# A change to a kernel

A Trainium2 kernel in raw Bass. Each change is traced through the code before it is run; then its result is given, and at the end why.

## The inputs

The reference program's inputs, by name, type and shape:

~~~text
L0_attn_x: float32 [2, 4096, 512]
L0_attn_Wq: float32 [512, 512]
L0_attn_Wk: float32 [512, 512]
L0_attn_Wv: float32 [512, 512]
L0_attn_Wa: float32 [512, 16]
L0_attn_ba: float32 [16]
L0_attn_Wb: float32 [512, 16]
L0_attn_bb: float32 [16]
L0_attn_Wg: float32 [512, 512]
L0_attn_Wo: float32 [512, 512]
L0_attn_g_norm: float32 [512]
L0_ffn_slot_init: float32 [64, 512]
L0_ffn_slot_scale: float32 [64, 1]
L0_ffn_w1: float32 [256, 1024]
L0_ffn_b1: float32 [256]
L0_ffn_w2: float32 [64, 256]
L0_ffn_b2: float32 [64]
L0_ffn_gru_wih: float32 [1536, 512]
L0_ffn_gru_whh: float32 [1536, 512]
L0_ffn_gru_bih: float32 [1536]
L0_ffn_gru_bhh: float32 [1536]
L0_ffn_wv: float32 [512, 512]
L0_ffn_bv: float32 [512]
L0_ffn_wo: float32 [512, 512]
L0_ffn_bo: float32 [512]
L0_ffn_tau: float32 [1]
~~~

## The kernel

This version passes the check below. Parts that the changes do not touch are left out, as marked.

~~~python
import numpy as np
import concourse.bass as bass
from concourse import mybir
from concourse.alu_op_type import AluOpType as ALU
from contextlib import ExitStack
f32 = mybir.dt.float32
i32 = mybir.dt.int32
ACT = mybir.ActivationFunctionType
AX = mybir.AxisListType
B, T, D = 2, 4096, 512
H, HD = 16, 32
NS, HID = 64, 256
P = 128
KC = D // P
NT = T // P
CH = 32
NC = P // CH
BIG = -3.0e38
def build(nc, x, Wq, Wk, Wv, Wa, ba, Wb, bb, Wg, Wo, g_norm, slot_init, slot_scale, w1, b1, w2, b2,
          wih, whh, bih, bhh, wv, bv, wo, bo, tau, out):
    ctx = ExitStack()
    with ctx:
# ... lines 23 to 36 left out
        WK = 4 * D + 2 * H
        W_K, W_Q, W_G, W_AB, W_V = 0, D, 2 * D, 3 * D, 3 * D + 2 * H
# ... lines 39 to 48 left out
        before = sb("before", P)
        upto = sb("upto", P)
        after = sb("after", P)
# ... lines 52 to 78 left out
        dm = [sb(f"dm{b}", H * (HD + 1)) for b in range(B)]
        E = [sb(f"E{b}", D) for b in range(B)]
        uw = [sb(f"uw{b}", 2 * D) for b in range(B)]
# ... lines 82 to 85 left out
        pk = [sb(f"pk{b}", 2 * D) for b in range(B)]
# ... lines 87 to 96 left out
        glx = sb("glx", NC * B * H)
# ... lines 98 to 100 left out
        def bc(col):
            return col.unsqueeze(2).to_broadcast([P, H, HD])
        def allheads(mask):
            return mask.unsqueeze(1).to_broadcast([P, H, HD])
        SMALL = {}
        at = 0
        for name, n in [("stats", 6), ("mv", 2), ("vs", 1), ("rstd", 1), ("nm", 1), ("nmr", 1),
# ... lines 108 to 110 left out
            SMALL[name] = (at, n)
            at += n
# ... lines 113 to 147 left out
        T = {name: sem2(name) for name in "gram_ps uw_ps nn pt qg uw ql".split()}
# ... lines 149 to 152 left out
        gq_turn, y1_turn = sem2("gq_turn"), sem2("y1_turn")
# ... lines 154 to 176 left out
        y_at = [banks(3, 2), banks(6, 2)]
# ... lines 178 to 182 left out
        gq_at = [[banks(6, 1), banks(5, 1)], [banks(2, 1), banks(5, 1)]]
# ... lines 184 to 218 left out
        wih_region = [(kqT[0], 2), (kqT[1], 2), (qg[0], 2), (qg[1], 2), (uw[0], 2), (uw[1], 2)]
# ... lines 220 to 241 left out
        wvn = [pk[k // 2][:, (k % 2) * D:(k % 2 + 1) * D] for k in range(KC)]
# ... lines 243 to 259 left out
        x2_mid = whole(kqT[0]) + whole(kqT[1]) + whole(qg[0]) + whole(qg[1]) + whole(uw[0]) + whole(uw[1])
# ... lines 261 to 263 left out
        at_all = [vk[0][:, 0:2 * D], vk[1][:, 0:2 * D], pk[0], pk[1]]
# ... lines 265 to 270 left out
        def mid(e, m):
            o_pe, o_act, o_dve = 9 * m, 8 * m, 9 * m
            if e is nc.tensor:
                mm, tr = nc.tensor.matmul, nc.tensor.transpose
                def turn(h):
# ... lines 276 to 278 left out
                def gate_product(dst, j, c, n):
                    for k in range(KC):
                        if j == 0 and k % 2 == 0:
                            e.wait_ge(mid_act, o_act + 1 + k // 2)
                        last = mm(dst, giT[:, k * P:(k + 1) * P], wihT_at(k, j)[:, c:c + n], start=(k == 0), stop=(k == KC - 1))
                    last.then_inc(mid_pe, 1)
                def value(k):
                    return mm(Bk[1][:, :], hTT[:, k * P:(k + 1) * P], voT_at(k), start=(k == 0), stop=(k == KC - 1))
                e.wait_ge(mid_dve, o_dve + 1)
                turn(0)
                e.wait_ge(mid_dve, o_dve + 2)
                turn(1)
# ... lines 291 to 298 left out
                turn(0)
# ... lines 300 to 302 left out
                turn(1)
# ... lines 304 to 324 left out
        def _(sp):
# ... lines 326 to 342 left out
            def load_rest(part):
                if part == 0:
                    for e in range(2):
                        load(pk[e][:, :].rearrange("p (k n) -> p k n", k=2),
# ... lines 347 to 359 left out
            def load_weights():
                wk = w_all[:, :].rearrange("p (k n) -> p k n", k=KC)
                for at, n, w in ((W_K, D, Wk), (W_V, D, Wv), (W_Q, D, Wq), (W_G, D, Wg), (W_AB, H, Wa), (W_AB + H, H, Wb)):
                    loadw(wk[:, :, at:at + n], w.rearrange("(k p) n -> p k n", p=P))
# ... lines 364 to 410 left out
            def since(sem_, value):
                if not isinstance(value, int) or value > 0:
                    sp.wait_ge(sem_, value)
# ... lines 414 to 466 left out
            def drain_loads():
                for b in range(B):
                    sp.wait_ge(y1_turn[b], 2 * NC * NT)
                for g in range(3):
                    at_load(g)
                for b in range(B):
                    sp.wait_ge(ch_ps[b], NC * NT)
# ... lines 474 to 629 left out
        def _(pe):
            mm, tr = nc.tensor.matmul, nc.tensor.transpose
# ... lines 632 to 650 left out
            def gh_part(r):
                pe.wait_ge(wt_ev, HSJ + 2 + r)
                for k in range(KC):
                    last = mm(gh_at, hsT[:, k * P:(k + 1) * P], whh_ring[r % 2][:, k * P:(k + 1) * P],
                              start=(k == 0), stop=(k == KC - 1))
                last.then_inc(gh_ps, 1)
            def value_part(k):
# ... lines 658 to 662 left out
                for e in range(KC):
                    last = mm(vo_at, wvn[e][:, k * P:(k + 1) * P], woT_at(e), start=(e == 0), stop=(e == KC - 1))
                last.then_inc(vo_ps, 1)
            def value_bias():
                pe.wait_ge(set_dve, 2)
                pe.wait_ge(vo_ev, KC)
                for e in range(KC):
                    last = mm(vo_at, bvx[:, e * P:(e + 1) * P], woT_at(e), start=(e == 0), stop=(e == KC - 1))
# ... lines 671 to 685 left out
            def route_hidden(n):
                for b in range(B):
                    pe.wait_ge(S["rxnT"], both(n, b))
                    for j2 in range(2):
                        for k in range(KC):
                            last = mm(ST[b][:, j2 * P:(j2 + 1) * P], w1T[:, k * HID + j2 * P:k * HID + (j2 + 1) * P],
                                      xnT[b][:, k * P:(k + 1) * P], start=(k == 0), stop=(k == KC - 1))
                    last.then_inc(S["h_ps"], 1)
            def route_logits(n):
                for b in range(B):
# ... lines 696 to 698 left out
                    for j2 in range(2):
                        last = mm(lgr_at[b], hT[b][:, j2 * P:(j2 + 1) * P], w2T[:, j2 * NS:(j2 + 1) * NS],
                                  start=(j2 == 0), stop=(j2 == 1))
                    last.then_inc(S["lg_ps"], 1)
            def route_slots(n):
                for b in range(B):
                    pe.wait_ge(S["al"], both(n, b))
                    mm(A[0][b * NS:(b + 1) * NS, :], alpha[:, b * NS:(b + 1) * NS], rx[n % 4][b][:, :],
                       start=(n == 1), stop=True, skip_group_check=True).then_inc(sl_ps, 1)
# ... lines 708 to 714 left out
            mm(A[0][:, :], aT_in[0:NS, :], hs[0:NS, :], start=True, stop=True).then_inc(set_pe, 1)
# ... lines 716 to 740 left out
            mm(Bk[1][:, 0:1], sums[:, :], ones[:, 0:1], start=True, stop=True).then_inc(last_sums, 1)
            mid(pe, 0)
            def q32(t, r, col, n):
                return t[CH * r:CH * (r + 1), col:col + n]
            def eight(t):
                return t.rearrange("p (h e) -> p h e", h=H // 2)
            def since(sem_, value):
                if not isinstance(value, int) or value > 0:
                    pe.wait_ge(sem_, value)
# ... lines 750 to 755 left out
            def ffn(n):
                pe.wait_ge(at_in, 16 * n)
                free((n - 2, (S["x2"], both(n - 2, 0))), (n - 1, (S["qn"], both(n - 1, 1))))
                free((n - 2, (T["uw"][1], nth(n - 2, 1))), (n - 1, (S["va"], both(n - 1, 1))))
                for b in range(B):
                    mm(ffn_at[b], aT_in[b * NS:(b + 1) * NS, :], sv[b * NS:(b + 1) * NS, :], start=True, stop=True)\
# ... lines 762 to 769 left out
            def project(b, at, n, dst, ks):
                for k in ks:
                    last = mm(dst, xnT[b][:, k * P:(k + 1) * P], w_all[:, k * WK + at:k * WK + at + n],
# ... lines 773 to 812 left out
            def proj_g(n, b, part):
# ... lines 814 to 819 left out
                for k in range(KC):
                    at = k * WK + W_G + part * P
                    last = mm(g_at[b][:, part * P:(part + 1) * P], w_all[:, at:at + P], xnT[b][:, k * P:(k + 1) * P],
# ... lines 823 to 825 left out
            def cum(n):
                pe.wait_ge(S["la"], n)
                free((n - 1, (T["uw"][1], nth(n - 1, 0))), (n, (S["kn"], both(n, 1))))
                for k, mask in enumerate((before, upto, after)):
                    mm(cum_at[:, 2 * k * H:2 * (k + 1) * H], mask[:, :], gla[:, :], start=(k == 0), stop=False, skip_group_check=True)
                for hq in range(NC):
                    last = mm(q32(cum_at, hq, 6 * H, 2 * H), ones[:, 0:HD], glx[:, hq * 2 * H:(hq + 1) * 2 * H],
                              start=False, stop=True, skip_group_check=True)
                last.then_inc(S["cum_ps"], 1)
            def dec(n, b):
# ... lines 836 to 840 left out
                mm(dec_at[b], after[:, :], dr[b][:, :], start=True, stop=True).then_inc(S["dec_ps"], 1)
            def gram(n, b, piece):
                part = piece // 2
                if piece == 0:
                    pe.wait_ge(S["kt"], both(n, b))
                    pe.wait_ge(S["qt"], both(n, b))
                    if b == 0:
                        free((n - 1, (T["uw"][0], nth(n - 1, 0))), (n, (S["kn"], both(n, 0))))
                    else:
                        free((n, (S["e4"], n)))
                if piece == 2:
                    if b == 0:
                        free((n - 2, (S["top"], both(n - 2 + NT, 1))), (n - 1, (T["qg"][0], nth(n - 1, 0))))
                    else:
                        free((n - 1, (S["ysq"], both(n - 1, 0))), (n, (S["va"], both(n, 0))))
                for h in range(piece * NC, (piece + 1) * NC):
                    at = (h - part * H // 2) * 2 * HD
                    for c in range(NC):
                        last = mm(q32(gram_at[b][part], c, at, 2 * HD), q32(kqT[b], c, h * 2 * HD, HD),
                                  q32(kqT[b], c, h * 2 * HD, 2 * HD), start=True, stop=True)
                if piece % 2 == 1:
                    last.then_inc(T["gram_ps"][b], 1)
            def apply_uw(n, b, piece):
                part = piece // 2
                if piece == 0:
                    pe.wait_ge(e_in[b], 16 * n)
                    pe.wait_ge(S["va"], both(n, b))
                    pe.wait_ge(S["vb"], both(n, b))
                    pe.wait_ge(S["kp"], both(n, b))
                    if b == 0:
                        free((n + 1, (S["kn"], both(n + 1, 0))), (n - 1, (S["yv"], both(n - 1, 1))))
                    else:
                        free((n + 1, (S["kn"], both(n + 1, 1))), (n - 1, (S["top"], both(n - 1 + NT, 0))))
                if piece == 2:
                    if b == 0:
                        free((n + 1, (S["va"], both(n + 1, 0))), (n - 1, (S["x2"], both(n - 1, 1))))
                    else:
                        free((n, (S["yv"], both(n, 0))))
                for h in range(piece * NC, (piece + 1) * NC):
                    at = (h - part * H // 2) * 2 * HD
                    for c in range(NC):
                        last = mm(q32(uw_at[b][part], c, at, 2 * HD), q32(E[b], c, h * HD, HD),
                                  vk3[b][CH * c:CH * (c + 1), n % 2::2 - n % 2, h, :], start=True, stop=True)
                if piece % 2 == 1:
                    last.then_inc(T["uw_ps"][b], 1)
            def qe_T(n, b, part):
                if part == 0:
                    pe.wait_ge(S["qe"], both(n, b))
                    if b == 0:
                        free((n - 1, (S["rxnT"], both(n - 1 + NT, 1))), (n, (T["pt"][0], nth(n, 1))))
                    else:
                        free((n + 1, (S["draw"], both(n + 1, 0))), (n, (S["gate"], both(n, 0))))
                else:
                    if b == 0:
                        free((n + 1, (S["xnT"], both(n + 1, 0))), (n - 1, (T["qg"][1], nth(n - 1, 1))))
                    else:
                        free((n + 1, (S["draw"], both(n + 1, 1))), (n, (T["qg"][0], nth(n, 1))))
                for k in range(2):
                    hb = 2 * part + k
# ... lines 900 to 907 stand in the diff
                    pe.wait_ge(S["kd"], both(n, b))
                    if part == 0:
                        if b == 0:
                            free((n, (T["uw"][0], nth(n, 1))))
                            free((n + 1, (S["va"], both(n + 1, 1))), (n - 1, (T["uw"][1], nth(n - 1, 1))))
                        else:
                            free((n + 1, (T["pt"][0], nth(n + 1, 1))), (n - 1, (S["top"], both(n - 1 + NT, 1))))
# ... lines 915 to 936 stand in the diff
                    pe.wait_ge(y1_turn[b], 2 * NC * n)
                since(scp[b], NC * (n - 1) + c)
                x = (c + 1) % 2
                for hb in range(KC):
                    for hq in range(NC):
                        at = (hb * NC + c) * 2 * HD
                        last = mm(q32(y_at[b], hq, at, 2 * HD), q32(st[b], hq, x * P + hb * HD, HD), q32(qg[b], hq, at, 2 * HD),
                                  start=False, stop=True, skip_group_check=True)
                last.then_inc(ch_ps[b], 1)
            def y_norm(n, b):
                pe.wait_ge(S["sqs"], both(n, b))
                if b == 0:
                    free((n, (S["ysq"], both(n, 0))))
                else:
                    free((n, (S["ysq"], both(n, 1))))
                mm(ones_at[b], sq[b][:, 0:P], ones[:, 0:1], start=True, stop=True).then_inc(S["ones_ps"], 1)
            def out_proj(n, b, part):
# ... lines 954 to 959 left out
                last = mm(wo_at[b], gate[b][:, part * P:(part + 1) * P], w_out[:, part * D:(part + 1) * D],
# ... lines 961 to 970 left out
            def hidden(n, b, part):
# ... lines 972 to 977 left out
                for k in range(KC):
                    last = mm(h_at[b][:, part * P:(part + 1) * P], w1T[:, k * HID + part * P:k * HID + (part + 1) * P],
# ... lines 980 to 982 left out
            def logits(n, b):
                pe.wait_ge(S["hT"], both(n + NT, b))
                if b == 1:
                    free((n + 1, (T["qg"][0], nth(n + 1, 0))), (n, (S["rxnT"], both(n + NT, 1))))
                for j2 in range(2):
                    last = mm(lg_at[b], hT2[b][:, j2 * P:(j2 + 1) * P], w2T[:, j2 * NS:(j2 + 1) * NS],
                              start=(j2 == 0), stop=(j2 == 1))
                last.then_inc(S["lg_ps"], 1)
            def slots(n):
                pe.wait_ge(S["al"], both(n + NT, 1))
                free((n + 2, (T["pt"][1], nth(n + 2, 0))), (n + 1, (T["uw"][1], nth(n + 1, 0))), (n, (S["top"], both(n + NT, 0))))
                for b in range(B):
                    mm(slot_at[b * NS:(b + 1) * NS, :], alpha[:, b * NS:(b + 1) * NS], rxn[b][:, :], start=True, stop=True).then_inc(S["slot_ps"], 1)
            def alpha_T(n):
                pe.wait_ge(S["al"], both(n + NT, 1))
# ... lines 998 to 1008 stand in the diff
                chain(NT - 3, 0, 0)
                dec(NT - 2, 0)
                gram(NT - 2, 0, 2)
                chain(NT - 3, 0, 1)
                apply_uw(NT - 3, 1, 1)
                qe_T(NT - 3, 1, 0)
                chain(NT - 3, 0, 2)
                cum(NT - 2)
                gram(NT - 2, 0, 3)
                chain(NT - 3, 0, 3)
                dec(NT - 2, 1)
                gram(NT - 2, 1, 0)
                gram(NT - 2, 1, 1)
                gram(NT - 2, 1, 2)
                gram(NT - 2, 1, 3)
                out_proj(NT - 3, 0, 0)
# ... lines 1025 to 1043 stand in the diff
                proj_vb(NT - 2, 1, 0)
                chain(NT - 3, 1, 2)
                proj_vb(NT - 2, 1, 1)
                proj_g(NT - 2, 0, 0)
                chain(NT - 3, 1, 3)
                proj_g(NT - 2, 0, 1)
                proj_g(NT - 2, 1, 0)
                out_proj(NT - 3, 1, 0)
                out_proj(NT - 3, 1, 1)
                out_proj(NT - 3, 1, 2)
                y_norm(NT - 3, 1)
                proj_g(NT - 2, 1, 1)
                out_proj(NT - 3, 1, 3)
                alpha_T(NT - 4)
# ... lines 1058 to 1071 left out
                qe_T(NT - 2, 0, 0)
# ... lines 1073 to 1077 left out
                qe_T(NT - 2, 0, 1)
                logits(NT - 3, 0)
# ... lines 1080 to 1105 left out
                logits(NT - 3, 1)
# ... lines 1107 to 1115 left out
                dec(NT - 1, 1)
                cum(NT - 1)
                chain(NT - 2, 0, 2)
                gram(NT - 1, 0, 3)
                chain(NT - 2, 0, 3)
                gram(NT - 1, 1, 0)
                gram(NT - 1, 1, 1)
                qe_T(NT - 2, 1, 0)
                out_proj(NT - 2, 0, 0)
                gram(NT - 1, 1, 2)
                out_proj(NT - 2, 0, 1)
                y_norm(NT - 2, 0)
                out_proj(NT - 2, 0, 2)
                gram(NT - 1, 1, 3)
# ... lines 1130 to 1145 stand in the diff
                chain(NT - 2, 1, 1)
                proj_g(NT - 1, 0, 1)
                chain(NT - 2, 1, 2)
                proj_g(NT - 1, 1, 0)
                proj_vb(NT - 1, 1, 0)
                proj_vb(NT - 1, 1, 1)
                chain(NT - 2, 1, 3)
                proj_g(NT - 1, 1, 1)
                first_xT(NT, 0)
                proj_g(NT - 1, 0, 2)
                proj_g(NT - 1, 0, 3)
                out_proj(NT - 2, 1, 0)
                y_norm(NT - 2, 1)
                last_xT(NT - 2, 0)
# ... lines 1160 to 1179 left out
                qe_T(NT - 1, 0, 0)
                qe_T(NT - 1, 0, 1)
                logits(NT - 2, 0)
# ... lines 1183 to 1189 left out
                proj_k(NT, 1, 1)
                proj_k(NT, 1, 2)
                proj_q(NT, 1, 0)
                proj_k(NT, 1, 3)
                proj_q(NT, 1, 1)
                apply_uw(NT - 1, 0, 0)
                apply_uw(NT - 1, 0, 1)
                apply_uw(NT - 1, 0, 2)
                apply_uw(NT - 1, 0, 3)
                proj_q(NT, 1, 2)
                apply_gy(NT - 1, 0, 0)
                apply_gy(NT - 1, 0, 1)
                apply_gy(NT - 1, 0, 2)
                apply_gy(NT - 1, 0, 3)
# ... lines 1204 to 1213 stand in the diff
                gram(NT, 0, 1)
                chain(NT - 1, 0, 1)
                chain(NT - 1, 0, 2)
                gram(NT, 0, 2)
                chain(NT - 1, 0, 3)
                apply_uw(NT - 1, 1, 1)
                dec(NT, 1)
                cum(NT)
                gram(NT, 0, 3)
                gram(NT, 1, 0)
                gram(NT, 1, 1)
                gram(NT, 1, 2)
                gram(NT, 1, 3)
                qe_T(NT - 1, 1, 0)
                out_proj(NT - 1, 0, 0)
                qe_T(NT - 1, 1, 1)
# ... lines 1230 to 1240 stand in the diff
                apply_gy(NT - 1, 1, 5)
                apply_gy(NT - 1, 1, 6)
                proj_g(NT, 0, 0)
                apply_gy(NT - 1, 1, 7)
                slots(NT - 2)
                proj_g(NT, 0, 1)
                proj_vb(NT, 1, 0)
                chain(NT - 1, 1, 0)
                proj_g(NT, 1, 0)
                proj_g(NT, 1, 1)
                chain(NT - 1, 1, 1)
                chain(NT - 1, 1, 2)
                proj_g(NT, 0, 2)
                proj_vb(NT, 1, 1)
# ... lines 1255 to 1264 left out
                y_norm(NT - 1, 1)
# ... lines 1266 to 1268 left out
                qe_T(NT, 0, 0)
# ... lines 1270 to 1275 left out
                qe_T(NT, 0, 1)
# ... lines 1277 to 1280 left out
                logits(NT - 1, 0)
                apply_gy(NT, 0, 4)
                apply_gy(NT, 0, 5)
                apply_gy(NT, 0, 6)
                apply_gy(NT, 0, 7)
                qe_T(NT, 1, 0)
                chain(NT, 0, 0)
                apply_uw(NT, 1, 0)
                chain(NT, 0, 1)
                logits(NT - 1, 1)
                chain(NT, 0, 2)
                chain(NT, 0, 3)
                apply_uw(NT, 1, 1)
# ... lines 1294 to 1306 stand in the diff
                apply_gy(NT, 1, 5)
                apply_gy(NT, 1, 6)
                apply_gy(NT, 1, 7)
                slots(NT - 1)
                chain(NT, 1, 0)
                chain(NT, 1, 1)
                chain(NT, 1, 2)
                chain(NT, 1, 3)
                alpha_T(NT - 1)
                out_proj(NT, 1, 0)
                out_proj(NT, 1, 1)
                last_xT(NT, 0)
                y_norm(NT, 1)
# ... lines 1320 to 1323 left out
                logits(NT, 0)
# ... lines 1325 to 1327 left out
                logits(NT, 1)
                slots(NT)
                alpha_T(NT)
            def first_pe():
# ... lines 1332 to 1385 left out
                qe_T(1, 0, 0)
# ... lines 1387 to 1399 left out
                qe_T(1, 0, 1)
# ... lines 1401 to 1421 left out
                qe_T(1, 1, 0)
                gram(2, 0, 1)
                gram(2, 0, 2)
                gram(2, 0, 3)
                chain(1, 0, 1)
                dec(2, 1)
                cum(2)
                chain(1, 0, 2)
                gram(2, 1, 0)
                chain(1, 0, 3)
                apply_gy(1, 1, 0)
                qe_T(1, 1, 1)
                out_proj(1, 0, 0)
                gram(2, 1, 1)
                gram(2, 1, 2)
                out_proj(1, 0, 1)
# ... lines 1438 to 1448 stand in the diff
                ffn(3)
                apply_gy(1, 1, 6)
                apply_gy(1, 1, 7)
                proj_g(2, 0, 0)
                chain(1, 1, 0)
                proj_g(2, 0, 1)
                chain(1, 1, 1)
                proj_g(2, 1, 0)
                proj_vb(2, 1, 0)
                chain(1, 1, 2)
                proj_g(2, 1, 1)
                chain(1, 1, 3)
                proj_g(2, 0, 2)
# ... lines 1462 to 1465 left out
                y_norm(1, 1)
# ... lines 1467 to 1479 left out
                qe_T(2, 0, 0)
# ... lines 1481 to 1486 left out
                logits(1, 0)
                proj_q(3, 0, 0)
                first_xT(3, 1)
                qe_T(2, 0, 1)
# ... lines 1491 to 1517 left out
                logits(1, 1)
# ... lines 1519 to 1533 left out
                y_norm(2, 0)
                qe_T(2, 1, 0)
# ... lines 1536 to 1541 left out
                qe_T(2, 1, 1)
# ... lines 1543 to 1550 left out
                slots(1)
# ... lines 1552 to 1566 left out
                y_norm(2, 1)
# ... lines 1568 to 1590 left out
                logits(2, 0)
                proj_va(4, 1, 0)
                proj_q(4, 0, 3)
                proj_va(4, 1, 1)
                hidden(2, 1, 1)
                proj_k(4, 1, 0)
                proj_q(4, 1, 0)
                qe_T(3, 0, 0)
                proj_k(4, 1, 1)
                proj_q(4, 1, 1)
                proj_k(4, 1, 2)
                proj_k(4, 1, 3)
                apply_uw(3, 0, 0)
                apply_uw(3, 0, 1)
                apply_uw(3, 0, 2)
# ... lines 1606 to 1624 stand in the diff
                chain(3, 0, 1)
                qe_T(3, 1, 0)
                chain(3, 0, 2)
                gram(4, 0, 2)
                chain(3, 0, 3)
                cum(4)
                dec(4, 1)
                gram(4, 0, 3)
                gram(4, 1, 0)
                out_proj(3, 0, 0)
                gram(4, 1, 1)
                out_proj(3, 0, 1)
                gram(4, 1, 2)
                gram(4, 1, 3)
                y_norm(3, 0)
                apply_gy(3, 1, 0)
# ... lines 1641 to 1650 stand in the diff
                apply_gy(3, 1, 6)
                apply_gy(3, 1, 7)
                slots(2)
                chain(3, 1, 0)
                proj_g(4, 0, 0)
                proj_g(4, 0, 1)
                ffn(5)
                chain(3, 1, 1)
                proj_vb(4, 1, 0)
                chain(3, 1, 2)
                chain(3, 1, 3)
                proj_g(4, 1, 0)
                proj_vb(4, 1, 1)
                last_xT(3, 0)
# ... lines 1665 to 1670 left out
                y_norm(3, 1)
# ... lines 1672 to 1689 left out
                qe_T(4, 0, 0)
                hidden(3, 1, 0)
                qe_T(4, 0, 1)
                logits(3, 0)
# ... lines 1694 to 1715 left out
            def step_pe(p, q, r, s):
# ... lines 1717 to 1726 left out
                if s is not None:
                    logits(s, 1)
# ... lines 1729 to 1738 left out
                    chain(r, 0, 3)
                if q is not None:
                    cum(q)
                    dec(q, 1)
                    gram(q, 0, 2)
                    gram(q, 0, 3)
                    gram(q, 1, 0)
                    gram(q, 1, 1)
                if r is not None:
                    qe_T(r, 1, 0)
                    y_norm(r, 0)
                    qe_T(r, 1, 1)
                if q is not None:
                    gram(q, 1, 2)
# ... lines 1753 to 1765 stand in the diff
                    apply_gy(r, 1, 5)
                    apply_gy(r, 1, 6)
                    apply_gy(r, 1, 7)
                if s is not None:
                    slots(s)
                if p is not None:
                    ffn(p)
                if r is not None:
                    chain(r, 1, 0)
                if q is not None:
                    proj_g(q, 0, 0)
                    proj_g(q, 0, 1)
                if r is not None:
                    chain(r, 1, 1)
# ... lines 1780 to 1796 left out
                if r is not None:
                    out_proj(r, 1, 0)
                    out_proj(r, 1, 1)
                    y_norm(r, 1)
# ... lines 1801 to 1819 left out
                if q is not None:
                    qe_T(q, 0, 0)
                    qe_T(q, 0, 1)
# ... lines 1823 to 1829 left out
                if r is not None:
                    logits(r, 0)
# ... lines 1832 to 1863 left out
            mm(lg_at[0][:, 0:1], sums[:, :], ones[:, 0:1], start=True, stop=True).then_inc(last_sums, 1)
            mid(pe, 1)
            for i in range(NT):
                if i % (NT // 4) == 0:
                    pe.wait_ge(at_x[i // (NT // 4)], 16)
                at = i % (NT // 4) * P
                for b in range(B):
                    if i >= 2:
                        pe.wait_ge(S["x1"], both(NT + i - 1, b))
                    mm(f2_bank[i % 2][b][:, :], at_all[i // (NT // 4)][b * NS:(b + 1) * NS, at:at + P], sv[b * NS:(b + 1) * NS, :],
                       start=True, stop=True).then_inc(S["ffn_ps"], 1)
        @block.scalar
        def _(sc):
# ... lines 1877 to 1927 left out
            def since(sem_, value):
                if not isinstance(value, int) or value > 0:
                    sc.wait_ge(sem_, value)
# ... lines 1931 to 1971 left out
            def y_mean(n, b):
                sc.wait_ge(S["ones_ps"], both(n, b))
                since(S["yrs"], both(n - 1, b))
                act(s(b, "yv"), ones_at[b], ACT.Identity, bias=eps[:, 0:1], scale=1.0 / D).then_inc(S["yv"], 1)
            def decay_exp(n):
                sc.wait_ge(S["cum_ps"], n)
                since(S["kp"], both(n - 1, 1))
                since(S["qe"], both(n - 1, 1))
                since(S["qaT"], both(n - 1, 1))
                since(S["kd"], both(n - 1, 1))
                act(e4, cum_at, ACT.Exp).then_inc(S["e4"], 1)
            def dec_exp(n, b):
                sc.wait_ge(S["dec_ps"], both(n, b))
# ... lines 1985 to 1994 stand in the diff
                    .then_inc(T["ql"][b], 1)
            def slot_copy(n):
                if n == NT:
                    return
                sc.wait_ge(S["slot_ps"], both(n, 1))
                since(S["sla"], n - 1)
                act(slt[:, :], slot_at, ACT.Copy).then_inc(S["slc"], 1)
            def y_square(n, b):
                sc.wait_ge(S["y3"], both(n, b))
                since(S["ones_ps"], both(n - 1, b))
                act(heads(sq[b]), heads(y_at[b], 2)[:, :, 0:HD], ACT.Square).then_inc(S["ysq"], 1)
            def last_normal(n, b):
                if n == NT and b == 0:
# ... lines 2008 to 2030 left out
            def last_act():
# ... lines 2032 to 2035 left out
                move_uw(NT - 3, 1, 0)
# ... lines 2037 to 2041 left out
                move_uw(NT - 3, 1, 1)
# ... lines 2043 to 2065 left out
                move_va(NT - 1, 0)
                gates_exp(NT - 1)
                key_square(NT - 1, 1)
                move_va(NT - 1, 1)
                move_uw(NT - 2, 0, 0)
                move_uw(NT - 2, 0, 1)
                gates_ln(NT - 1)
                move_gq(NT - 2, 0, 0)
                move_gq(NT - 2, 0, 1)
                query_square(NT - 1, 1)
                last_exp(NT - 3, 1)
                move_uw(NT - 2, 1, 0)
                dec_exp(NT - 1, 0)
                dec_exp(NT - 1, 1)
# ... lines 2080 to 2087 stand in the diff
                first_normal(NT, 0)
                move_vb(NT - 1, 1)
                y_square(NT - 2, 1)
                last_move(NT - 2, 0)
                y_mean(NT - 2, 1)
                move_xT(NT, 0)
                gate_of(NT - 1, 0)
                last_aT(NT - 3)
                gate_of(NT - 1, 1)
                last_normal(NT - 2, 1)
                last_gelu(NT - 2, 0)
                key_square(NT, 0)
                move_vb(NT, 0)
                last_move(NT - 2, 1)
# ... lines 2102 to 2109 left out
                move_uw(NT - 1, 0, 0)
                move_uw(NT - 1, 0, 1)
# ... lines 2112 to 2118 left out
                move_uw(NT - 1, 1, 0)
# ... lines 2120 to 2123 left out
                move_uw(NT - 1, 1, 1)
# ... lines 2125 to 2137 left out
                move_uw(NT, 0, 0)
                move_uw(NT, 0, 1)
# ... lines 2140 to 2143 left out
                move_uw(NT, 1, 0)
# ... lines 2145 to 2148 left out
                move_uw(NT, 1, 1)
# ... lines 2150 to 2165 left out
            def first_act():
# ... lines 2167 to 2196 left out
                move_uw(1, 0, 0)
                move_uw(1, 0, 1)
# ... lines 2199 to 2203 left out
                move_uw(1, 1, 0)
# ... lines 2205 to 2208 left out
                move_uw(1, 1, 1)
# ... lines 2210 to 2233 left out
                move_uw(2, 0, 0)
                key_square(3, 1)
                move_uw(2, 0, 1)
# ... lines 2237 to 2241 left out
                move_uw(2, 1, 0)
# ... lines 2243 to 2247 left out
                move_uw(2, 1, 1)
# ... lines 2249 to 2275 left out
                move_uw(3, 0, 0)
                move_uw(3, 0, 1)
# ... lines 2278 to 2282 left out
                move_uw(3, 1, 0)
# ... lines 2284 to 2288 left out
                move_uw(3, 1, 1)
# ... lines 2290 to 2311 left out
                move_uw(4, 0, 0)
                move_va(5, 1)
                last_gelu(3, 1)
                move_uw(4, 0, 1)
# ... lines 2316 to 2319 left out
            def step_act(p, q, r, s):
                if r is not None:
                    move_gq(r, 0, 0)
                    move_gq(r, 0, 1)
                if q is not None:
                    query_square(q, 1)
                if r is not None:
                    move_uw(r, 1, 0)
                if s is not None:
                    last_exp(s, 1)
                if q is not None:
                    dec_exp(q, 0)
                if r is not None:
                    y_square(r, 0)
                if q is not None:
                    decay_exp(q)
# ... lines 2336 to 2343 stand in the diff
                    slot_copy(s)
                if q is not None:
                    move_vb(q, 1)
                if p is not None:
                    first_normal(p, 0)
                if s is not None:
                    last_aT(s)
                if r is not None:
                    y_square(r, 1)
                if p is not None:
                    move_xT(p, 0)
                if r is not None:
                    y_mean(r, 1)
# ... lines 2357 to 2379 left out
                if q is not None:
                    move_uw(q, 0, 0)
                    move_uw(q, 0, 1)
# ... lines 2383 to 2398 left out
        def _(pl):
# ... lines 2400 to 2427 left out
            def since(sem_, value):
                if not isinstance(value, int) or value > 0:
                    pl.wait_ge(sem_, value)
# ... lines 2431 to 2455 left out
            def beta_mask(n, b):
# ... lines 2457 to 2459 left out
                own(g.tensor_tensor(D33[b][:, :, 1:HD + 1], allheads(tri[:, :]), bc(gbe[:, b * H:(b + 1) * H]), ALU.mult))
            def decay_mask(n, b):
                pl.wait_ge(S["draw"], both(n, b))
                g.tensor_tensor(D33[b][:, :, 1:HD + 1], heads(dr[b]), D33[b][:, :, 1:HD + 1], ALU.mult).then_inc(S["d33"], 1)
# ... lines 2464 to 2468 left out
            def key_written(n, b):
# ... lines 2470 to 2473 left out
                since(y1_turn[b], 2 * NC * (n - 1))
                g.tensor_tensor(heads(pk[b], 2)[:, :, HD:2 * HD], heads(kn[b]), bc(s(b, "bel")), ALU.mult).then_inc(S["kd"], 1)
# ... lines 2476 to 2481 left out
            def query_decayed(n, b):
                pl.wait_ge(S["e4"], n)
                pl.wait_ge(S["qn"], both(n, b))
                since(y1_turn[b], 2 * NC * (n - 1))
# ... lines 2486 to 2755 left out
        def _(ve):
# ... lines 2757 to 2818 left out
            def top_of(n, b, logits):
                lg, rep = lgt[b][:, 0:NS], lgt[b][:, NS:2 * NS]
                ve.wait_ge(S["lg_ps"], both(n, b))
                own(stt(lg, logits, itau[:, :], b2s[:, :], ALU.mult, ALU.add))
# ... lines 2823 to 2915 left out
            def since(sem_, value):
                if not isinstance(value, int) or value > 0:
                    ve.wait_ge(sem_, value)
# ... lines 2919 to 2943 left out
            def gates_decay(n):
# ... lines 2945 to 2948 left out
                tt(glx[:, :].rearrange("p (q x c) -> p q x c", q=NC, c=NC),
                   gla.rearrange("p (x q) -> p q x", q=NC).unsqueeze(3).to_broadcast([P, NC, B * KC, NC]),
                   chunk[:, 0:P:CH].unsqueeze(1).unsqueeze(1).to_broadcast([P, NC, B * KC, NC]), ALU.mult).then_inc(S["la"], 1)
# ... lines 2952 to 2973 left out
            def key_turn(n, b):
                since(T["gram_ps"][b], 2 * (n - 1))
                ve.wait_ge(S["kn"], both(n, b))
                v.transpose(heads(kqT[b], 2)[:, :, 0:HD], heads(kn[b])).then_inc(S["kt"], 1)
            def query_turn(n, b):
                since(T["gram_ps"][b], 2 * (n - 1))
                ve.wait_ge(S["qn"], both(n, b))
                v.transpose(heads(kqT[b], 2)[:, :, HD:2 * HD], heads(qs[b])).then_inc(S["qt"], 1)
            def some(part):
                return slice(part * H // 2, (part + 1) * H // 2)
            def eight(t):
                return t.rearrange("p (h e) -> p h e", h=H // 2)
            def coupling(n, b, part):
                ve.wait_ge(T["gram_ps"][b], nth(n, part))
                if part == 0:
                    ve.wait_ge(S["d33"], both(n, b))
                    since(n_out, 32 * (n - 1))
                stt(heads(nn[b])[:, some(part), :], eight(gram_at[b][part])[:, :, 0:HD], -1.0, D33[b][:, some(part), 0:HD],
# ... lines 2992 to 2998 stand in the diff
                if first == 1:
                    ve.wait_ge(n_in, 32 * n)
                    v.memset(yblk[:, 0:2 * D:CH + 1], 1.0)
                N = nblk.rearrange("p (s t) -> p s t", s=CH)
                Y = yblk.rearrange("p (r t) -> p r t", r=CH)
                for s_ in range(first, last):
                    rows, cols = s_, CH - 1 - s_
                    o = outer[:, 0:rows * cols].rearrange("p (r t) -> p r t", r=rows)
                    own(tt(o, Y[:, 0:rows, s_:s_ + 1].to_broadcast([P, rows, cols]),
                           N[:, s_:s_ + 1, s_ + 1:CH].to_broadcast([P, rows, cols]), ALU.mult))
                    ins = tt(Y[:, 0:rows, s_ + 1:CH], Y[:, 0:rows, s_ + 1:CH], o, ALU.add)
                    if s_ < CH - 2:
                        own(ins)
                    else:
                        ins.then_inc(inv, 1)
            def chunk_kept(n, b, part):
                ve.wait_ge(T["ql"][b], nth(n, part))
                if part == 0:
                    ve.wait_ge(S["qaT"], both(n, b))
                    since(ch_ps[b], NC * (n - 1))
                tt(heads(qg[b], 2)[:, some(part), HD:2 * HD], eight(gq_at[b][part])[:, :, HD:2 * HD],
                   heads(qa[b][:, D:2 * D])[:, some(part), :], ALU.add).then_inc(T["qg"][b], 1)
            def state(n, b, c):
                ve.wait_ge(ch_ps[b], NC * (n - 1) + c + 1)
                new = y_at[b].rearrange("p (k c e) -> p k c e", k=KC, c=NC)[:, :, c, HD:2 * HD]
                v.transpose(st[b][:, (c % 2) * P:(c % 2 + 1) * P].rearrange("p (k e) -> p k e", k=KC), new).then_inc(scp[b], 1)
            def gated(n, b):
                ve.wait_ge(ch_ps[b], NC * n)
                ve.wait_ge(S["gate"], both(n, b))
                tt(heads(gate[b]), heads(y_at[b], 2)[:, :, 0:HD], heads(gate[b]), ALU.mult).then_inc(S["y3"], 1)
# ... lines 3029 to 3597 left out
~~~

## The check

Each version is built for the chip and then run in the instruction-level simulator with its race detector on. The run must end, and the outputs must be finite and agree with the reference within bounds. A version can fail by a data race, a semaphore race, a deadlock, NaN or inf, wrong values, a read of memory that it has not written, or a refusal by the build. The simulator fills memory that was never written with NaN and refuses most reads of bytes that still belong to an earlier tile. The race detector takes semaphore waits and drains, with what follows from them, as order. Queue order serves between TensorE's matmuls and transposes, except in the row-tile case below; on another engine it does not order a compute instruction's write after an earlier compute instruction's read, whatever the distance. It also counts as data races, when nothing orders them, two engines on one PSUM bank and 32-partition quadrant, reads included; two matmuls from different row tiles of one tiling mode into one bank and quadrant; and two Pool instructions in which different Q7 cores both read or both write the same 16 partitions, the cores being counted from each operand's start partition. A wait on an engine's compute instruction covers its earlier compute instructions. Most reads of SBUF or PSUM bytes last written under another tensor's name are refused, padding included.

## Change 1, to the kernel above

~~~diff
--- before.py
+++ after.py
@@ -900,8 +900,8 @@
                     mm(eight(gq_at[b][part])[:, k * NC:(k + 1) * NC, 0:HD], qa[b][:, hb * P:(hb + 1) * P],
                        ident[:, :].rearrange("p (c e) -> p c e", c=NC), start=(k == 0), stop=False, skip_group_check=True)
             def apply_gy(n, b, piece):
-                part, r = piece // NC, piece % NC
-                turn = 2 * NC * (n - 1) + piece
+                part, r = piece % 2, piece // 2
+                turn = 2 * NC * (n - 1) + piece - 1
                 if r == 0:
                     pe.wait_ge(T["uw"][b], nth(n, part))
                     pe.wait_ge(T["pt"][b], nth(n, part))
@@ -915,22 +915,20 @@
                             free((n + 1, (T["pt"][0], nth(n + 1, 0))), (n, (T["uw"][0], nth(n, 0))))
                 else:
                     pe.wait_ge(gq_turn[b], turn)
-                for k in range(2):
-                    for c in range(NC):
-                        hq = (c + r) % NC
-                        at = ((2 * part + k) * NC + hq) * 2 * HD
-                        last = mm(q32(gq_at[b][part], hq, (k * NC + c) * 2 * HD, 2 * HD), q32(uw[b], c, at + HD, HD),
-                                  q32(pk[b], c, at, 2 * HD), start=False, stop=True, skip_group_check=True)
-                last.then_inc(gq_turn[b], 1)
-                if r > 0:
                     pe.wait_ge(y1_turn[b], turn)
                 for k in range(2):
                     for c in range(NC):
                         hq = (c + r) % NC
                         at = ((2 * part + k) * NC + hq) * 2 * HD
-                        last = mm(q32(y_at[b], hq, ((2 * part + k) * NC + c) * 2 * HD, 2 * HD), q32(uw[b], c, at, HD),
-                                  q32(pk[b], c, at, 2 * HD), start=(k == 0 and r == 0), stop=False, skip_group_check=True)
-                last.then_inc(y1_turn[b], 1)
+                        gq = mm(q32(gq_at[b][part], hq, (k * NC + c) * 2 * HD, 2 * HD), q32(uw[b], c, at + HD, HD),
+                                q32(pk[b], c, at, 2 * HD), start=False, stop=True, skip_group_check=True)
+                    for c in range(NC):
+                        hq = (c + r + 2) % NC
+                        at = ((2 * part + k) * NC + hq) * 2 * HD
+                        y1 = mm(q32(y_at[b], hq, ((2 * part + k) * NC + c) * 2 * HD, 2 * HD), q32(uw[b], c, at, HD),
+                                q32(pk[b], c, at, 2 * HD), start=(k == 0 and r == 0), stop=False, skip_group_check=True)
+                gq.then_inc(gq_turn[b], 1)
+                y1.then_inc(y1_turn[b], 1)
             def chain(n, b, c):
                 if c == 0:
                     pe.wait_ge(T["qg"][b], 2 * n)
@@ -998,11 +996,11 @@
                 free((n + 2, (S["vb"], both(n + 2, 1))), (n, (S["slc"], n)))
                 tr(aT_at, alpha[:, :], ident[:, :]).then_inc(aT_ps, 1)
             def last_pe():
-                gram(NT - 2, 0, 0)
-                logits(NT - 4, 1)
                 proj_q(NT - 2, 1, 2)
                 apply_gy(NT - 3, 0, 6)
                 apply_gy(NT - 3, 0, 7)
+                gram(NT - 2, 0, 0)
+                logits(NT - 4, 1)
                 proj_q(NT - 2, 1, 3)
                 apply_uw(NT - 3, 1, 0)
                 gram(NT - 2, 0, 1)
@@ -1025,19 +1023,19 @@
                 out_proj(NT - 3, 0, 1)
                 apply_gy(NT - 3, 1, 0)
                 y_norm(NT - 3, 0)
+                apply_uw(NT - 3, 1, 2)
+                apply_uw(NT - 3, 1, 3)
+                qe_T(NT - 3, 1, 1)
                 apply_gy(NT - 3, 1, 1)
                 out_proj(NT - 3, 0, 2)
-                apply_uw(NT - 3, 1, 2)
                 out_proj(NT - 3, 0, 3)
                 apply_gy(NT - 3, 1, 2)
-                apply_uw(NT - 3, 1, 3)
                 apply_gy(NT - 3, 1, 3)
-                qe_T(NT - 3, 1, 1)
                 apply_gy(NT - 3, 1, 4)
-                slots(NT - 4)
                 apply_gy(NT - 3, 1, 5)
                 apply_gy(NT - 3, 1, 6)
                 apply_gy(NT - 3, 1, 7)
+                slots(NT - 4)
                 ffn(NT - 1)
                 chain(NT - 3, 1, 0)
                 chain(NT - 3, 1, 1)
@@ -1130,16 +1128,16 @@
                 apply_gy(NT - 2, 1, 0)
                 apply_uw(NT - 2, 1, 2)
                 out_proj(NT - 2, 0, 3)
+                apply_uw(NT - 2, 1, 3)
+                qe_T(NT - 2, 1, 1)
                 apply_gy(NT - 2, 1, 1)
                 apply_gy(NT - 2, 1, 2)
-                qe_T(NT - 2, 1, 1)
                 apply_gy(NT - 2, 1, 3)
-                apply_uw(NT - 2, 1, 3)
-                slots(NT - 3)
                 apply_gy(NT - 2, 1, 4)
                 apply_gy(NT - 2, 1, 5)
                 apply_gy(NT - 2, 1, 6)
                 apply_gy(NT - 2, 1, 7)
+                slots(NT - 3)
                 ffn(NT)
                 chain(NT - 2, 1, 0)
                 proj_g(NT - 1, 0, 0)
@@ -1204,10 +1202,10 @@
                 proj_q(NT, 1, 3)
                 apply_gy(NT - 1, 0, 4)
                 apply_gy(NT - 1, 0, 5)
-                gram(NT, 0, 0)
                 apply_gy(NT - 1, 0, 6)
                 dec(NT, 0)
                 apply_gy(NT - 1, 0, 7)
+                gram(NT, 0, 0)
                 logits(NT - 2, 1)
                 apply_uw(NT - 1, 1, 0)
                 chain(NT - 1, 0, 0)
@@ -1230,11 +1228,11 @@
                 y_norm(NT - 1, 0)
                 out_proj(NT - 1, 0, 1)
                 apply_gy(NT - 1, 1, 0)
+                apply_uw(NT - 1, 1, 2)
+                apply_uw(NT - 1, 1, 3)
                 apply_gy(NT - 1, 1, 1)
                 out_proj(NT - 1, 0, 2)
-                apply_uw(NT - 1, 1, 2)
                 out_proj(NT - 1, 0, 3)
-                apply_uw(NT - 1, 1, 3)
                 apply_gy(NT - 1, 1, 2)
                 apply_gy(NT - 1, 1, 3)
                 apply_gy(NT - 1, 1, 4)
@@ -1294,13 +1292,13 @@
                 qe_T(NT, 1, 1)
                 out_proj(NT, 0, 0)
                 apply_gy(NT, 1, 0)
+                y_norm(NT, 0)
+                apply_uw(NT, 1, 2)
+                apply_uw(NT, 1, 3)
                 apply_gy(NT, 1, 1)
                 out_proj(NT, 0, 1)
                 apply_gy(NT, 1, 2)
-                y_norm(NT, 0)
                 out_proj(NT, 0, 2)
-                apply_uw(NT, 1, 2)
-                apply_uw(NT, 1, 3)
                 apply_gy(NT, 1, 3)
                 out_proj(NT, 0, 3)
                 apply_gy(NT, 1, 4)
@@ -1438,11 +1436,11 @@
                 out_proj(1, 0, 2)
                 y_norm(1, 0)
                 gram(2, 1, 3)
+                apply_uw(1, 1, 2)
+                apply_uw(1, 1, 3)
                 apply_gy(1, 1, 1)
                 out_proj(1, 0, 3)
                 apply_gy(1, 1, 2)
-                apply_uw(1, 1, 2)
-                apply_uw(1, 1, 3)
                 apply_gy(1, 1, 3)
                 apply_gy(1, 1, 4)
                 apply_gy(1, 1, 5)
@@ -1606,19 +1604,19 @@
                 apply_uw(3, 0, 3)
                 proj_q(4, 1, 2)
                 apply_gy(3, 0, 0)
+                qe_T(3, 0, 1)
                 apply_gy(3, 0, 1)
                 apply_gy(3, 0, 2)
-                qe_T(3, 0, 1)
                 apply_gy(3, 0, 3)
                 apply_gy(3, 0, 4)
                 proj_q(4, 1, 3)
-                logits(2, 1)
                 apply_gy(3, 0, 5)
                 apply_uw(3, 1, 0)
                 apply_uw(3, 1, 1)
                 dec(4, 0)
                 apply_gy(3, 0, 6)
                 apply_gy(3, 0, 7)
+                logits(2, 1)
                 gram(4, 0, 0)
                 gram(4, 0, 1)
                 chain(3, 0, 0)
@@ -1641,10 +1639,10 @@
                 out_proj(3, 0, 2)
                 qe_T(3, 1, 1)
                 apply_uw(3, 1, 2)
+                apply_uw(3, 1, 3)
                 apply_gy(3, 1, 1)
                 out_proj(3, 0, 3)
                 apply_gy(3, 1, 2)
-                apply_uw(3, 1, 3)
                 apply_gy(3, 1, 3)
                 apply_gy(3, 1, 4)
                 apply_gy(3, 1, 5)
@@ -1753,13 +1751,13 @@
                     gram(q, 1, 3)
                 if r is not None:
                     apply_gy(r, 1, 0)
+                    apply_uw(r, 1, 2)
+                    apply_uw(r, 1, 3)
                     apply_gy(r, 1, 1)
                     out_proj(r, 0, 0)
                     out_proj(r, 0, 1)
                     apply_gy(r, 1, 2)
                     apply_gy(r, 1, 3)
-                    apply_uw(r, 1, 2)
-                    apply_uw(r, 1, 3)
                     out_proj(r, 0, 2)
                     out_proj(r, 0, 3)
                     apply_gy(r, 1, 4)
@@ -1985,10 +1983,10 @@
                 act(dr[b][:, :], dec_at[b], ACT.Exp).then_inc(S["draw"], 1)
             def move_uw(n, b, part):
                 sc.wait_ge(T["uw_ps"][b], nth(n, part))
-                since(y1_turn[b], 2 * NC * (n - 2) + NC * (part + 1))
+                since(y1_turn[b], 2 * NC * (n - 2) + 2 * NC - 1 + part)
                 act(uw[b][:, part * D:(part + 1) * D], uw_at[b][part], ACT.Copy).then_inc(T["uw"][b], 1)
             def move_gq(n, b, part):
-                sc.wait_ge(gq_turn[b], 2 * NC * (n - 1) + NC * (part + 1))
+                sc.wait_ge(gq_turn[b], 2 * NC * (n - 1) + 2 * NC - 1 + part)
                 since(ch_ps[b], NC * (n - 1))
                 rows = slice(part * H // 2, (part + 1) * H // 2)
                 act(heads(qg[b], 2)[:, rows, 0:HD], gq_at[b][part].rearrange("p (h e) -> p h e", h=H // 2)[:, :, 0:HD], ACT.Copy)\
@@ -2080,8 +2078,8 @@
                 decay_exp(NT - 1)
                 y_square(NT - 2, 0)
                 y_mean(NT - 2, 0)
+                move_uw(NT - 2, 1, 1)
                 move_gq(NT - 2, 1, 0)
-                move_uw(NT - 2, 1, 1)
                 last_normal(NT - 2, 0)
                 move_gq(NT - 2, 1, 1)
                 slot_copy(NT - 3)
@@ -2336,8 +2334,8 @@
                     dec_exp(q, 1)
                 if r is not None:
                     y_mean(r, 0)
+                    move_uw(r, 1, 1)
                     move_gq(r, 1, 0)
-                    move_uw(r, 1, 1)
                     move_gq(r, 1, 1)
                     last_normal(r, 0)
                 if s is not None:
@@ -2992,7 +2990,7 @@
                     ALU.mult, ALU.mult).then_inc(T["nn"][b], 1)
             def reading(n, b, part):
                 ve.wait_ge(T["gram_ps"][b], nth(n, part))
-                since(y1_turn[b], 2 * NC * (n - 2) + NC * (part + 1))
+                since(y1_turn[b], 2 * NC * (n - 2) + 2 * NC - 1 + part)
                 tt(heads(pk[b], 2)[:, some(part), 0:HD], eight(gram_at[b][part])[:, :, HD:2 * HD], D33[b][:, some(part), 1:HD + 1], ALU.mult)\
                     .then_inc(T["pt"][b], 1)
             def invert(n, first, last):
~~~

### Trace

1. The hunks in diff order.
 - `apply_gy`: `part, r = piece % 2, piece // 2`, `turn` reduced by one. The gq and y1 loops are merged, y1 uses `hq = (c + r + 2) % NC`, and both turns are incremented at the end. It touches `gq_at`, `y_at`, `uw`, `pk`, `gq_turn` and `y1_turn`.
 - `last_pe` start: `gram(NT-2,0,0)` and `logits(NT-4,1)` go behind gy pieces 6 and 7.
 - NT-3, b=1: `apply_uw` 2, 3 and `qe_T(..,1,1)` go before piece 1; `slots` goes after 7.
 - NT-2, b=1: the same for `apply_uw` 3, `qe_T` and `slots`.
 - NT-1, b=0: `gram(NT,0,0)` goes after 7. NT-1, b=1: `apply_uw` 2, 3 go before piece 1.
 - NT, b=1: `y_norm(NT,0)` and `apply_uw` 2, 3 go before piece 1.
 - Tiles 1 and 3 and `step_pe`: like moves, plus `qe_T(3,0,1)` and `logits(2,1)`.
 - `move_uw`, `move_gq`, `reading`: thresholds become `2*NC - 1 + part` above the base.
 - ACT: `move_uw(.,1,1)` goes before `move_gq(.,1,0)` at two sites.

2. Piece numbering. Pieces 0..7 give (part, r) = (0,0),(1,0),(0,1),(1,1),(0,2),(1,2),(0,3),(1,3). For n=1, piece 2 waits for 1 on both turns, so piece 0 is complete. Piece 3 waits for 2, so piece 1 is complete; piece 7 waits for 6, so piece 5 is complete. For n=5, piece 6 waits for 32+5=37, which is pieces 0..4 of that tile. Each wait names the previous piece of the same part. Only PE increments these semaphores, once per piece.

3. Do row tiles collide in a bank? `y_at[b]` columns are `((2*part+k)*4+c)*64`: part 0 takes 0..511, the first bank, and part 1 takes 512..1023, the second. Within a piece each quadrant receives one row tile: gq at r=1 maps c=0→1, 1→2, 2→3, 3→0; y1 at r=1 maps c=0→3, 1→0, 2→1, 3→2. For k=0 and k=1 the mapping repeats. The next r changes the row tile, and the step 2 waits order it. gq for b=0 lies in banks 6 and 5 against y in 3 and 4; for b=1 in 2 and 5 against 6 and 7. Within a batch they are disjoint.

4. Does the rotation by 2 still produce the sum? Over r=0..3, (c+r+2)%4 visits every quadrant once per c. Source `at` uses the same `hq`, and the destination block is indexed by `c`, so all 16 products per k appear once. The set equals the old one.

5. PSUM bits. `start=(k == 0 and r == 0)` fires once per quadrant in each part's bank, before any other y1 write there: piece 0 for the first bank, piece 1 for the second. PSUM's zero region in the Trainium skill is bank × quadrant, so part 1's clear leaves part 0 alone. Later writes find clear bits and overwrite their disjoint columns. gq has no start and relies on `qe_T` having opened the bank, so `qe_T(n,b,1)` must precede piece 1.

6. `qe_T` before piece 1, by site: NT-3 b=1 moved; NT-2 b=1 moved; NT-1 b=1 already at the end of the preceding block; NT b=1 before `out_proj(NT,0,0)`; tile 1 b=1 before `gram(2,1,1)`; tile 3 b=0 moved, b=1 before `apply_uw(3,1,2)`; `step_pe` b=1 before `gram(q,1,2)`. NT-1 b=0 has both first. For NT b=0 four omitted lines follow `qe_T(NT,0,1)`, and pieces 4..7 come next. Tile 2 and NT-2 b=0 are not printed in full.

7. Piece 1 also waits `T["uw"][b]` for part 1, thus `apply_uw` 3 and `move_uw(.,.,1)`. Every printed b=1 site puts 2 and 3 before piece 1. `apply_uw(n,1,2)` needs `S["yv"]` of (n,0), hence `y_norm(n,0)` first: true at NT-3, NT-2, NT-1, 1, 3 and in the step, and at NT by the moved `y_norm`.

8. ACT in the step: `move_gq(r,1,0)` now needs gq piece 6, which PE reaches only after `move_uw(r,1,1)`. The old order would be a cycle; the swap removes it, and `y_mean(r,0)` still stands ahead. The NT-2 swap is the same. At other sites the neighbours are left out.

9. Thresholds. n=2, part 0: `move_uw` waits 0+7, which is pieces 0..6, the last part 0 read of `uw`. Part 1 waits 8. `reading` overwrites the same halves of `pk` with the same values. `move_gq` at n=1 waits 7 and 8: complete sums. `key_written` and `query_decayed` wait for full multiples of 8, unaffected.

10. Is part 1's y bank free at piece 1? The `free` lines, all under `if part == 0`, run at piece 0. For b=0 one names `T["uw"][0]` nth(n,1); for b=1 they name both halves of `T["pt"][0]` for n+1. Both banks are covered before piece 1. Entering r=0 off the diagonal after diagonal gram or uw writes is safe, since those evacuation waits imply the matmuls completed. At n=NT the b=1 fallbacks are `top` of NT-1 and `T["uw"][0]`; `logits(NT-1,1)` stands after `apply_gy(NT,0,7)` in queue order and covers the bank 6 writes. `chain` waits `y1_turn` for 8n, covering r=3.

11. Who waited on part 0 ending at piece 3? `logits(n,1)` waits `T["qg"][0]` nth(n+1,0), now piece 6. `logits(NT-4,1)`, `logits(2,1)`, `logits(NT-2,1)` and `logits(NT-1,1)` stand after piece 7. In `step_pe`, `logits(s,1)` sits beside omitted lines, so the place of pieces 6 and 7 cannot be read.

12. `slots(n)` waits `T["pt"][1]` nth(n+2,0), whose `reading` waits for b=1 piece 6 of tile n+1. NT-4, NT-3, NT-2, NT-1, 2 and the step all have `slots` after 7. This delay is handled deliberately.

13. Does anything before piece 6 wait behind that later `reading` on VectorE? In tile 1, `ffn(3)` stays between pieces 5 and 6 and waits `S["x2"]` of (1,0) and `T["uw"][1]` nth(1,1). The latter is already required by piece 1. If `x2` comes from VectorE and lies behind `reading(2,1,0)`, which needs 7 on `y1_turn[1]`, a cycle closes. The VectorE schedule is left out, so this stays open. At the other printed sites `ffn` is after 7.

14. `dec(4,0)` between pieces 5 and 6 of (3,0): `qe_T(n,1,0)` frees on `draw` of batch 0, which places `dec_at[0]` with bank 2, not 5 or 6. `gram(4,0,0)` comes after 7.

15. Weighing: arithmetic, bits, row tiles and thresholds close. Residual risk is a deadlock in schedules not printed, first `ffn(3)` and `logits(s,1)`. The riskiest new access is y1 of piece 1 into the second y bank; the part 0 `free` lines close it. The forecast is a pass, with deadlock as the alternative.

Verdict before the run: it passes the check (chance of passing: 77 in 100).

### Result

The version passed the check. It also gave the right result on a Trainium2 chip.

## Why change 1 passed

A near version deadlocked:

~~~text
DeadlockException: Deadlock detected!
simulate(): machine quiescent with 41 timeline(s) still parked — deadlock:
  Core 0: ACT waits for PE, PE waits for ACT.
  Core 0: ACT is stuck at I-37168 (EventSemaphore, just before kernel.py:1973): ones_ps (Sem137) is 62 and must be
~~~

From that version to this one:

~~~diff
--- before.py
+++ after.py
@@ -1293,4 +1293,5 @@
                 out_proj(NT, 0, 0)
                 apply_gy(NT, 1, 0)
+                y_norm(NT, 0)
                 apply_uw(NT, 1, 2)
                 apply_uw(NT, 1, 3)
@@ -1298,5 +1299,4 @@
                 out_proj(NT, 0, 1)
                 apply_gy(NT, 1, 2)
-                y_norm(NT, 0)
                 out_proj(NT, 0, 2)
                 apply_gy(NT, 1, 3)
~~~

The rule comes from the code. `y_norm(NT, 0)` must be issued on TensorE before anything that waits for `S["yv"]` of (NT, 0), or for an ACT copy queued behind `y_mean(NT, 0)`.

The easiest place to break this is tile NT, b=1. With `part, r = piece % 2, piece // 2`, piece 1 becomes part 1 at r=0. It therefore waits for `T["uw"][1]` nth(n,1), and `apply_uw` pieces 2 and 3 must come before it. `apply_uw(NT, 1, 2)` itself carries `free((n, (S["yv"], both(n, 0))))`, while `y_mean` produces `yv` only after `sc.wait_ge(S["ones_ps"], both(n, b))`. The moved `y_norm(NT, 0)` supplies that increment first.

The near version left `y_norm(NT, 0)` after `apply_uw(NT, 1, 2)` and `apply_gy(NT, 1, 2)`. Its message shows ACT stuck with `ones_ps` at 62, and ACT and PE waiting for each other. With NT = 32, two increments per tile give 62 after tile 31, so the missing one is the 63rd, from `y_norm(NT, 0)`. The message does not name PE's wait; it is likely the `yv` wait of `apply_uw(NT, 1, 2)`, the body of `free` being left out.

In the earlier kernel `y_norm(NT, 0)` already stood before `apply_uw(NT, 1, 2)`. The `apply_gy` pieces 1 and 2 ahead of it were part 0 with r of 1 and 2, and waited for no part 1 copy.

The trace in hindsight. The forecast was right. Step 7 decided it: "`apply_uw(n,1,2)` needs `S["yv"]` of (n,0), hence `y_norm(n,0)` first", with the moved `y_norm` named for NT.



Step 13 left `ffn(3)` open because the VectorE schedule is left out. Step 11 left the place of `logits(s,1)` open beside omitted lines. The pass settles both: neither deadlocks. Step 6 could not see all of the tile 2, NT-2 and NT batch 0 sites, and step 8 could not see the other ACT neighbours; those too are settled by the run only. Steps 7 and 10 read `free` without its body.

To carry over. When pieces are renumbered so that a later half's first piece comes early, list the waits this piece and its newly advanced producers carry. Then check, at every unrolled call site, that the instruction feeding each wait through another engine is already issued.
